# A change to a kernel

A Trainium2 kernel in raw Bass. Each change is traced through the code before it is run; then its result is given, and at the end why.

## The inputs

From the reference program:

~~~python
kernel_name = 'mk_adj_resnorm_d2_adj_64_ac3c1c'
~~~

The reference program's inputs, by name, type and shape:

~~~text
x: float32 [4096, 64]
adj: float32 [4096, 4096]
L0_gnn_W1: float32 [64, 64]
L0_gnn_wih1: float32 [192, 64]
L0_gnn_whh1: float32 [192, 64]
L0_gnn_bih1: float32 [192]
L0_gnn_bhh1: float32 [192]
L0_gnn_W2: float32 [64, 64]
L0_gnn_wih2: float32 [192, 64]
L0_gnn_whh2: float32 [192, 64]
L0_gnn_bih2: float32 [192]
L0_gnn_bhh2: float32 [192]
L1_gnn_weight: float32 [64, 64]
L1_gnn_bias: float32 [64]
~~~

## The kernel

This version passes the check below. Parts that the changes do not touch are left out, as marked.

~~~python
from contextlib import ExitStack
import concourse.bass as bass
from concourse import mybir
F32 = mybir.dt.float32
BF16 = mybir.dt.bfloat16
F16 = mybir.dt.float16
U8 = mybir.dt.uint8
U16 = mybir.dt.uint16
I32 = mybir.dt.int32
ALU = mybir.AluOpType
ACT = mybir.ActivationFunctionType
AX_X = mybir.AxisListType.X
P = 128
N = 4096
D = 64
CW = 512
NCH = N // CW
KT = CW // P
NT = N // P
NP = NT // 2
NQ = NT // 4
PW = 2 * CW
QW = 4 * CW
SLOTS = 8
NEIGH = 100
BIG = 128
CODE_SHIFT = 27
EXP_ONE = 1 << 23
EPS = 1e-5
RSUMS = NT - 2
SET_POOL = 13
ACC_READY = 4
P1_GATES, P1_SIG, P1_T, P1_TANH, P1_H, P1_RELU, P1_NODE, P1_OUT = 0, 1, 2, 3, 4, 5, 5, 6
P2_GATES, P2_SIG, P2_T, P2_TANH, P2_H, P2_RELU, P2_NODE = 1, 2, 3, 4, 5, 6, 7
P2_SQUARE, P2_NORM, P2_X1T, P2_SUP, P2_SPLIT, P2_CENTER = 8, 9, 11, 12, 14, 15
BLOCKS = {0: 0, 2: 1, 4: 2, 6: 3, 8: 4, 10: 5, 12: 6, 13: 7}
LAST_ACT = [(6, 0), (6, 2), (6, 4), (6, 6), (7, 0), (7, 2), (7, 1), (7, 3), (7, 4), (7, 6)]
LAST_DVE = [(6, 7), (6, 1), (6, 3), (6, 5), (7, 5), (7, 7)]
LAST_ACT_STEPS, LAST_DVE_STEPS = [1, 3, 5, 7, 9, 12], [1, 6, 10, 12]
def build(nc, adj_t, x_t, w1, w2, wih1_t, whh1_t, wih2_t, whh2_t, bih1, bhh1, bih2, bhh2,
          weight_t, bias, out, h_dram):
    with ExitStack() as ctx:
        def sb(name, shape, dt):
            return ctx.enter_context(nc.sbuf_tensor(name, shape, dt))
        def sem(name):
            return ctx.enter_context(nc.semaphore(name))
        codes = sb("codes", [P, NCH * NT * CW], U8)
        x_t_sb = codes[0:D, (NCH - 1) * NT * CW:].bitcast(F32)
        stream = sb("stream", [P, SLOTS, PW], F32)
        s_in = sb("s_in", [P, NT * D], F32)
        x1b = s_in
        s_mid = sb("s_mid", [P, NT * D], F32)
        end = s_mid[:, :].rearrange("p (r k d) -> p r k d", k=KT, d=D)
        y, ysq, o_n = end[:, 0:4], end[:, 4:6], end[:, 6:8]
        shared = sb("shared", [P, NCH * CW], F32)
        out_acc = shared[:, :]
# ... lines 57 to 72 left out
        var = sb("var", [P, 4, KT], F32)
        rstd = sb("rstd", [P, 4, KT], F32)
        mhalf = sb("mhalf", [P, KT], F32)
        sup = sb("sup", [P, KT, 2, D], F16)
        w_rz = [sb(f"w_rz{i}", [P, P], F32) for i in range(2)]
        w_n = [sb(f"w_n{i}", [P, P], F32) for i in range(2)]
        w12 = sb("w12", [P, D], F32)
        b_i = sb("b_i", [P, 2], F32)
        b_h = sb("b_h", [P, 2], F32)
        b_rz = sb("b_rz", [P, 2], F32)
        b_n = sb("b_n", [P, 2], F32)
        w_t = sb("w_t", [P, D], F32)
        ones_f = sb("ones_f", [D, P], F32)
        w_max = sb("w_max", [P, 4], F32)
# ... lines 87 to 95 left out
        code_bias = sb("code_bias", [P, 1], F32)
        m_acc, rz_ps, n_ps, spare_ps = [
            ctx.enter_context(nc.psum_tensor(f"bank{i}", [P, CW], F32)) for i in range(4)]
        node_ps = rz_ps
        cnt = [ctx.enter_context(nc.psum_tensor(f"wide{i}", [P, PW], F32)) for i in range(2)]
        out_ps = [cnt[0][:, 0:CW], cnt[1][:, 0:CW], cnt[0][:, CW:PW], cnt[1][:, CW:PW]]
        end_ps = out_ps + [spare_ps, m_acc, n_ps, rz_ps]
        def acc_part(b, part):
            return out_acc[:, b * CW:(b + 1) * CW].rearrange("p (t h d) -> p t h d", h=2, d=D)[
                :, :, part, :]
        def last_w(c, b):
            at = b * NT * CW + (c - (NCH - 2)) * 2 * KT * CW
            return codes[:, at:at + 2 * KT * CW].bitcast(BF16)
        def nodes(ps):
            return ps[:, 0:KT * D].rearrange("p (k d) -> p k d", d=D)
        x_first, x_rest, consts_loaded = sem("x_first"), sem("x_rest"), sem("consts_loaded")
        adj_in = [sem(f"adj_in{i}") for i in range(SLOTS)]
        pair_used, mask_made, rsum_made = sem("pair_used"), sem("mask_made"), sem("rsum_made")
        cnt_done, codes_made = sem("cnt_done"), sem("codes_made")
        xw_done, xw_copied = sem("xw_done"), sem("xw_copied")
        high_copied, low_copied, m_ready = sem("high_copied"), sem("low_copied"), sem("m_ready")
        state_in, rz_done, gates_done = sem("state_in"), sem("rz_done"), sem("gates_done")
        rz_made = sem("rz_made")
        t_made, n_made, d_made, h_made = sem("t_made"), sem("n_made"), sem("d_made"), sem("h_made")
        h_stored, node_done, s_mid_made = sem("h_stored"), sem("node_done"), sem("s_mid_made")
        x_c_in, sq_made, sums_of_sq = sem("x_c_in"), sem("sq_made"), sem("sums_of_sq")
        var_made, rstd_made, x1_made = sem("var_made"), sem("rstd_made"), sem("x1_made")
        xb_made, centred, x1b_made = sem("xb_made"), sem("centred"), sem("x1b_made")
        x1t_done, x1t_copied = sem("x1t_done"), sem("x1t_copied")
        sup_done, sup_high, sup_made = sem("sup_done"), sem("sup_high"), sem("sup_made")
        wexp_made = [sem(f"wexp_made{i}") for i in range(2)]
        last_by_act, last_by_dve = sem("last_by_act"), sem("last_by_dve")
        block_done, acc_added = sem("block_done"), sem("acc_added")
        parts_summed, base_made = sem("parts_summed"), sem("base_made")
        half_made, y_made, o_made = sem("half_made"), sem("y_made"), sem("o_made")
        out_stored = [sem(f"out_stored{i}") for i in range(2)]
        set_pool, set_dve, scale_made = sem("set_pool"), sem("set_dve"), sem("scale_made")
        w_max_made, bound_done = sem("w_max_made"), sem("bound_done")
        w_s_done, w_s_made = sem("w_s_done"), sem("w_s_made")
        block = ctx.enter_context(nc.Block())
        @block.sync
        def _(sp):
            def slot_free(freed, with_mask):
                sp.wait_ge(pair_used, freed)
                if with_mask:
                    sp.wait_ge(mask_made, freed)
            def load(q, src):
                sp.dma_start(stream[:, q % SLOTS, :], src).then_inc(adj_in[q % SLOTS], 16)
            def state(g, src):
                if g is not None:
                    sp.wait_ge(d_made, g)
                sp.dma_start(mx[D:P, :], src).then_inc(state_in, 16)
            def pass1(ic, first):
                for q in range(NP):
                    if not first or q >= SLOTS:
                        slot_free(ic * NP + q - SLOTS + 1, True)
                    if q == NP - 1:
                        state(None if first else 3 * ic - 2, x_t[:, bass.ts(ic, CW)])
                    load(q, adj_t[ic, NP - 1 - q])
                    if first and q == 1:
                        sp.dma_start(x_t_sb[:, 0:N - CW], x_t[:, 0:N - CW]).then_inc(x_rest, 16)
            def pass2(ic, first):
                for q in range(NP):
                    slot_free((NCH + ic) * NP + q - SLOTS + 1, first and q < SLOTS)
                    if q == NP - 1:
                        sp.wait_ge(h_stored, 16 * (ic + 1))
                        state(3 * (NCH + ic) - 2, h_dram[:, bass.ts(ic, CW)])
                        if not first:
                            sp.wait_ge(node_done, NCH + ic)
                        sp.dma_start(h_c[0:D, :], x_t[:, bass.ts(ic, CW)]).then_inc(x_c_in, 16)
                    load(q, adj_t[ic, q])
            sp.dma_start(x_t_sb[:, N - CW:N], x_t[:, N - CW:N]).then_inc(x_first, 16)
            sp.dma_start(w12[0:D, :], w1).then_inc(x_first, 16)
            pass1(0, True)
            with sp.Fori(1, NCH) as ic:
                pass1(ic, False)
            pass2(0, True)
            with sp.Fori(1, NCH) as ic:
                pass2(ic, False)
            for b in range(NCH):
                sp.wait_ge(o_made, b + 1)
                sp.dma_start(out[b], o_n[:, b % 2]).then_inc(out_stored[b % 2], 16)
            for i in range(2):
                sp.wait_ge(out_stored[i], 16 * (NCH // 2))
            sp.wait_ge(h_stored, 16 * NCH)
        @block.tensor
        def _(pe):
            def x_w1(u):
                if u == 0:
                    pe.wait_ge(x_first, 32)
                if u == 1:
                    pe.wait_ge(x_rest, 16)
                if u >= 2:
                    pe.wait_ge(xw_copied, u - 1)
                c = NCH - 1 - u
                for k in range(KT):
                    last = nc.tensor.matmul((rz_ps, n_ps)[u % 2][:, k * D:(k + 1) * D],
                                            x_t_sb[:, (c * KT + k) * P:(c * KT + k + 1) * P],
                                            w12[0:D, :], start=True, stop=True)
                last.then_inc(xw_done, 1)
            def product(ic, q, pair, s, npass):
                pe.wait_ge(adj_in[q % SLOTS],
                           16 * ((ic + npass * NCH) * (NP // SLOTS) + q // SLOTS + 1))
                for u in range(2):
                    t = 2 * pair + u
                    last = nc.tensor.matmul(m_acc[D * u:D * (u + 1), :], s[:, t * D:(t + 1) * D],
                                            stream[:, q % SLOTS, u * CW:(u + 1) * CW],
                                            start=(q == 0), stop=(q == NP - 1))
                last.then_inc(pair_used, 1)
            def counts(ic, qd, early):
                r = qd % 2
                pe.wait_ge(mask_made, ic * NP + 2 * qd + 2)
                m = [masks[:, r * QW + u * CW:r * QW + (u + 1) * CW] for u in range(4)]
                s = [rsums[:, r * QW + u * CW:r * QW + (u + 1) * CW] for u in range(4)]
# ... lines 210 to 212 left out
                for u in (3, 2, 1, 0):
                    if not early and u % 2:
                        pe.wait_ge(codes_made, 2 * (ic * NQ + qd) - (1 if u == 3 else 0))
                    to = cnt[u // 2][:, (u % 2) * CW:(u % 2 + 1) * CW]
                    last = nc.tensor.matmul(to, tri[:, :], m[u], start=True, stop=s[u] is None)
                    if s[u] is not None:
                        last = nc.tensor.matmul(to, neg_ones[:, :], s[u], start=False, stop=True)
                last.then_inc(cnt_done, 1)
            def gates(g, layer, free):
                pe.wait_ge(m_ready, g + 1)
                pe.wait_ge(state_in, 16 * (g + 1))
                for f in free:
                    pe.wait_ge(*f)
                nc.tensor.matmul(rz_ps[:, :], w_rz[layer][:, :], mx[:, :], start=True, stop=True)\
                    .then_inc(rz_done, 1)
                nc.tensor.matmul(n_ps[:, :], w_n[layer][:, :], mx[:, :], start=True, stop=True)\
                    .then_inc(gates_done, 1)
            def node(g, layer):
                pe.wait_ge(h_made, g + 1)
                if layer:
                    pe.wait_ge(x_c_in, 16 * (g - NCH + 1))
                lo, rhs = (D, w12) if layer == 0 else (0, centre)
                for k in range(KT):
                    last = nc.tensor.matmul(node_ps[:, k * D:(k + 1) * D],
                                            h_c[lo:P, k * P:(k + 1) * P], rhs[lo:P, :],
                                            start=True, stop=True)
                last.then_inc(node_done, 1)
            def x1_turn(c):
                pe.wait_ge(x1_made, c + 1)
                for k in range(KT):
                    last = nc.tensor.matmul(node_ps[0:D, k * P:(k + 1) * P], x1[:, k, :],
                                            ident[:, :], start=True, stop=True)
                last.then_inc(x1t_done, 1)
            def support(c):
                pe.wait_ge(x1t_copied, c + 1)
                for k in range(KT):
                    last = nc.tensor.matmul(node_ps[:, k * D:(k + 1) * D],
                                            x1_t[:, k * P:(k + 1) * P], w_s[:, :],
                                            start=True, stop=True)
                last.then_inc(sup_done, 1)
            def share(to, w, start, stop):
                for t in range(KT):
                    for k in range(KT):
                        last = nc.tensor.matmul(to[:, t * P:(t + 1) * P],
                                                w[:, k * CW + t * P:k * CW + (t + 1) * P],
                                                sup[:, k, :, :], start=start and t + k == 0,
                                                stop=stop and t + k == 2 * KT - 2)
                return last
            def product_block(c, b):
                if b == 0:
                    pe.wait_ge(sup_made, c + 1)
                pe.wait_ge(wexp_made[b % 2], c * (NCH // 2) + b // 2 + 1)
                pe.wait_ge(acc_added, c * NCH + b - 3 + ACC_READY)
                share(out_ps[b % 4], wexp[:, b % 2, :], True, True).then_inc(block_done, 1)
            def last_block(c, b, to, start, stop):
                if (c, b) in LAST_ACT:
                    pe.wait_ge(last_by_act, LAST_ACT.index((c, b)) + 1)
                else:
                    pe.wait_ge(last_by_dve, LAST_DVE.index((c, b)) + 1)
                return share(to, last_w(c, b), start, stop)
            def m_acc_free(g):
                pe.wait_ge(high_copied, g)
                pe.wait_ge(low_copied, g)
            def pass1(ic, first, second=False):
                for qd in range(NQ):
                    if qd == 0 and not first:
                        m_acc_free(ic)
                    if first:
                        pe.wait_ge(xw_copied, qd + 1)
                    for q in (2 * qd, 2 * qd + 1):
                        product(ic, q, NP - 1 - q, s_in, 0)
                    if first and qd < NQ - 1:
                        x_w1(qd + 1)
                    if first and qd == 5:
                        pe.wait_ge(w_max_made, 1)
                        nc.tensor.matmul(spare_ps[:, 0:1], ones_f[:, :], w_max[0:D, 0:1],
                                         start=True, stop=True).then_inc(bound_done, 1)
                    if qd > 0:
                        counts(ic, qd - 1, first and qd == 1)
                    elif not first:
                        counts(ic - 1, NQ - 1, False)
                    if not first:
                        if qd == P1_GATES:
                            gates(ic - 1, 0, [] if second else
                                  [(h_made, ic - 1), (s_mid_made, ic - 1)])
                        if qd == P1_NODE:
                            node(ic - 1, 0)
            x_w1(0)
            pe.wait_ge(set_pool, SET_POOL)
            pass1(0, True)
            pe.wait_ge(scale_made, 1)
            nc.tensor.matmul(spare_ps[0:D, 0:D], w_t[0:D, :], centre_s[0:D, :], start=True,
                             stop=True).then_inc(w_s_done, 1)
            pass1(1, False, True)
            with pe.Fori(2, NCH) as ic:
                pass1(ic, False)
            def pass2(ic, deferred):
                g = NCH + ic - 1
                for q in range(NP):
                    if deferred >= 2 and q in BLOCKS:
                        product_block(ic - 2, BLOCKS[q])
                    if q == 0:
                        m_acc_free(NCH + ic)
                        if deferred == 0:
                            pe.wait_ge(s_mid_made, NCH - 1)
                    if deferred == 0 and q == NP - KT // 2:
                        pe.wait_ge(s_mid_made, NCH)
                    product(ic, q, q, s_mid, 1)
                    if deferred == 0 and q == 0:
                        counts(NCH - 1, NQ - 1, False)
                    if q == P2_GATES:
                        gates(g, 1 if deferred else 0,
                              [(h_made, g), (sup_made, ic - 1) if deferred >= 2 else
                               (s_mid_made, NCH - 1 + deferred)])
                    if q == P2_NODE:
                        node(g, 1 if deferred else 0)
                    if deferred:
                        if q == P2_X1T:
                            x1_turn(ic - 1)
                        if q == P2_SUP:
                            support(ic - 1)
            pass2(0, 0)
            pass2(1, 1)
            pe.wait_ge(codes_made, 2 * NCH * NQ)
            with pe.Fori(2, NCH - 1) as ic:
                pass2(ic, 2)
            pass2(NCH - 1, 3)
            c, g = NCH - 2, 2 * NCH - 1
            pe.wait_ge(sup_made, c + 1)
            last_block(c, 7, spare_ps, True, True).then_inc(block_done, 1)
            gates(g, 1, [(h_made, g)])
            for b in range(4):
                pe.wait_ge(acc_added, c * NCH + b - 3 + ACC_READY)
                last_block(c, b, end_ps[b], True, False)
            m_acc_free(g + 1)
            last_block(c, 5, end_ps[5], True, False)
            pe.wait_ge(acc_added, c * NCH + 1 + ACC_READY)
            last_block(c, 4, end_ps[4], True, False)
            pe.wait_ge(t_made, 2 * (g + 1))
            last_block(c, 6, end_ps[6], True, False)
            node(g, 1)
            x1_turn(NCH - 1)
            support(NCH - 1)
            pe.wait_ge(sup_made, NCH)
            for b in range(NCH):
                last_block(NCH - 1, b, end_ps[b], b == NCH - 1, True).then_inc(block_done, 1)
        @block.scalar
        def _(act):
            act.dma_start(w12[D:P, :], w2).then_inc(consts_loaded, 16)
            for half in range(2):
                act.dma_start(w_t[half * D:(half + 1) * D, :], weight_t).then_inc(consts_loaded, 16)
            act.wait_ge(set_pool, SET_POOL)
            for i, (wih, whh, bi, bh) in enumerate(((wih1_t, whh1_t, bih1, bhh1),
                                                    (wih2_t, whh2_t, bih2, bhh2))):
                act.dma_start(w_rz[i][0:D, :], wih[:, 0:P]).then_inc(consts_loaded, 16)
                act.dma_start(w_rz[i][D:P, :], whh[:, 0:P]).then_inc(consts_loaded, 16)
                act.dma_start(w_n[i][0:D, D:P], wih[:, P:3 * D]).then_inc(consts_loaded, 16)
                act.dma_start(w_n[i][D:P, 0:D], whh[:, P:3 * D]).then_inc(consts_loaded, 16)
                act.dma_start(b_i[:, i:i + 1], bi[0:P, :]).then_inc(consts_loaded, 16)
                act.dma_start(b_h[:, i:i + 1], bh[0:P, :]).then_inc(consts_loaded, 16)
                act.dma_start(b_n[0:D, i:i + 1], bh[P:3 * D, :]).then_inc(consts_loaded, 16)
                act.dma_start(b_n[D:P, i:i + 1], bi[P:3 * D, :]).then_inc(consts_loaded, 16)
            act.dma_start(bias_b[:, :, :], bias).then_inc(consts_loaded, 16)
            def code(ic, qd):
                act.wait_ge(cnt_done, ic * NQ + qd + 1)
                for w in (1, 0):
                    at = (NQ - 1 - qd) * QW + w * PW
                    nc.scalar.activation(codes[:, bass.ds(ic * (NT * CW) + at, PW)], cnt[w][:, :],
                                         ACT.Relu, bias=code_bias[:, :]).then_inc(codes_made, 1)
            def high(g, first):
                act.wait_ge(pair_used, (g + 1) * NP)
                if not first:
                    act.wait_ge(m_ready, g)
                nc.scalar.activation(m_high, m_acc[D:P, :], ACT.Copy).then_inc(high_copied, 1)
            def sigmoids(g, layer, first):
                act.wait_ge(rz_done, g + 1)
                if not first:
                    act.wait_ge(d_made, 3 * g)
                nc.scalar.activation(rz[:, :], rz_ps[:, :], ACT.Sigmoid,
                                     bias=b_rz[:, layer:layer + 1]).then_inc(rz_made, 1)
            def tanh(g, layer):
                act.wait_ge(t_made, 2 * (g + 1))
                nc.scalar.activation(n_g, t_n, ACT.Tanh,
                                     bias=b_n[D:P, layer:layer + 1]).then_inc(n_made, 1)
            def relu(g, first, stored=None, store_to=None):
                act.wait_ge(d_made, 3 * (g + 1))
                if not first:
                    act.wait_ge(node_done, g)
                if stored is not None:
                    act.wait_ge(h_stored, stored)
                nc.scalar.activation(h_c[D:P, :], t_n, ACT.Relu).then_inc(h_made, 1)
                if store_to is not None:
                    act.wait_ge(h_made, g + 1)
                    act.dma_start(store_to, h_c[D:P, :]).then_inc(h_stored, 16)
            def square(c, first):
                act.wait_ge(node_done, NCH + c + 1)
                if not first:
                    act.wait_ge(sums_of_sq, c)
                nc.scalar.activation(sq[:, :, :], nodes(node_ps), ACT.Square).then_inc(sq_made, 1)
            def x1_turned(c):
                act.wait_ge(x1t_done, c + 1)
                nc.scalar.activation(x1_t, node_ps[0:D, :], ACT.Copy).then_inc(x1t_copied, 1)
            def split_high(c, first):
                act.wait_ge(sup_done, c + 1)
                if not first and c < NCH - 1:
                    act.wait_ge(block_done, c * NCH)
                nc.scalar.activation(sup[:, :, 0, :], nodes(node_ps), ACT.Copy)\
                    .then_inc(sup_high, 1)
            def expand(c, b, early=False):
                if not early:
                    act.wait_ge(block_done, c * NCH + b - 1)
                nc.scalar.activation(wexp[:, b % 2, :].bitcast(U16),
                                     codes[:, bass.ds(c * (KT * CW) + b * NT * CW, KT * CW)],
                                     ACT.Copy, scale=float(P)).then_inc(wexp_made[0], 1)
            def expand_last(n):
                c, b = LAST_ACT[n]
                at = c * KT * CW + b * NT * CW
                nc.scalar.activation(last_w(c, b).bitcast(U16), codes[:, at:at + KT * CW],
                                     ACT.Copy, scale=float(P)).then_inc(last_by_act, 1)
            def pass1(ic, first, second=False):
                for qd in range(NQ):
                    if not first and qd == 0:
                        high(ic - 1, second)
                        code(ic - 1, NQ - 2)
                    elif not first and qd == 1:
                        code(ic - 1, NQ - 1)
                    elif qd > 1:
                        code(ic, qd - 2)
                    if not first:
                        if qd == P1_SIG:
                            sigmoids(ic - 1, 0, second)
                        if qd == P1_TANH:
                            tanh(ic - 1, 0)
                        if qd == P1_RELU:
                            relu(ic - 1, second, None if second else 16 * (ic - 1),
                                 h_dram[:, bass.ts(ic - 1, CW)])
            pass1(0, True)
            act.wait_ge(set_dve, 3)
            pass1(1, False, True)
            with act.Fori(2, NCH) as ic:
                pass1(ic, False)
            def pass2(ic, deferred):
                g = NCH + ic - 1
                layer = 1 if deferred else 0
                for q in range(NP):
                    if q == 0:
                        high(g, False)
                        if deferred == 0:
                            code(NCH - 1, NQ - 2)
                            code(NCH - 1, NQ - 1)
                    if q == P2_SIG:
                        sigmoids(g, layer, False)
                    if q == P2_TANH:
                        tanh(g, layer)
                    if q == P2_RELU:
                        if deferred == 0:
                            relu(g, False, 16 * (NCH - 1), h_dram[:, bass.ts(NCH - 1, CW)])
                        else:
                            relu(g, False, 16 * NCH if deferred == 1 else None)
                    if deferred:
                        if q == P2_SQUARE:
                            square(ic - 1, deferred == 1)
                        if q == P2_X1T:
                            x1_turned(ic - 1)
                        if q == P2_SPLIT:
                            split_high(ic - 1, deferred == 1)
                    if deferred >= 2 and q in BLOCKS and BLOCKS[q] % 2 and BLOCKS[q] < NCH - 1:
                        expand(ic - 2, BLOCKS[q] + 1)
                    if deferred == 3 and q in LAST_ACT_STEPS:
                        expand_last(LAST_ACT_STEPS.index(q))
                if deferred in (1, 2):
                    expand(ic - 1, 0, deferred == 1)
            pass2(0, 0)
            pass2(1, 1)
            with act.Fori(2, NCH - 1) as ic:
                pass2(ic, 2)
            pass2(NCH - 1, 3)
            g = 2 * NCH - 1
            high(g, False)
            sigmoids(g, 1, False)
            expand_last(6)
            tanh(g, 1)
            expand_last(7)
            relu(g, False)
            square(NCH - 1, False)
            expand_last(8)
            x1_turned(NCH - 1)
            split_high(NCH - 1, False)
            expand_last(9)
            for i in range(NCH + 2):
                if i < NCH:
                    act.wait_ge(y_made, i + 1)
                    if i >= 2:
                        act.wait_ge(sums_of_sq, NCH + i - 1)
                    nc.scalar.activation(ysq[:, i % 2], y[:, i % 4], ACT.Square)\
                        .then_inc(sq_made, 1)
                if i >= 2:
                    b = i - 2
                    act.wait_ge(rstd_made, NCH + b + 1)
                    if b >= 2:
                        act.wait_ge(out_stored[b % 2], 16 * (b // 2))
                    for k in range(KT):
                        last = nc.scalar.activation(o_n[:, b % 2, k, :], y[:, b % 4, k, :],
                                                    ACT.Copy, scale=rstd[:, b % 4, k:k + 1])
                    last.then_inc(o_made, 1)
        @block.gpsimd
        def _(pool):
            for i in range(2):
                nc.gpsimd.memset(w_n[i][:, :], 0.0).then_inc(set_pool, 1)
            nc.gpsimd.memset(ident[:, :], 0.0).then_inc(set_pool, 1)
            nc.gpsimd.memset(tri[:, :], -1.0).then_inc(set_pool, 1)
            nc.gpsimd.memset(neg_ones[:, :], -1.0).then_inc(set_pool, 1)
            nc.gpsimd.memset(code_bias[:, :], float(NEIGH - BIG)).then_inc(set_pool, 1)
            nc.gpsimd.memset(mhalf[:, :], -0.5).then_inc(set_pool, 1)
            nc.gpsimd.memset(centre[:, :], -1.0 / D).then_inc(set_pool, 1)
            pool.wait_ge(set_pool, 8)
            nc.gpsimd.affine_select(out=ident[:, :], in_=ident[:, :], compare_op=ALU.not_equal,
                                    fill=1.0, base=0, pattern=[[-1, P]],
                                    channel_multiplier=1).then_inc(set_pool, 1)
            nc.gpsimd.affine_select(out=tri[:, :], in_=tri[:, :], compare_op=ALU.is_gt, fill=0.0,
                                    base=0, pattern=[[-1, P]], channel_multiplier=1)\
                .then_inc(set_pool, 1)
            pool.wait_ge(set_pool, 10)
            nc.gpsimd.affine_select(out=tri[:, :], in_=tri[:, :], compare_op=ALU.not_equal,
                                    fill=float(BIG), base=0, pattern=[[-1, P]],
                                    channel_multiplier=1).then_inc(set_pool, 1)
            nc.gpsimd.memset(stat[:, :, :], 0.0).then_inc(set_pool, 1)
            nc.gpsimd.memset(ones_f[:, :], 1.0).then_inc(set_pool, 1)
            pool.wait_ge(cnt_done, NCH * NQ)
            pool.wait_ge(rsum_made, NCH * RSUMS)
            nc.gpsimd.memset(out_acc, 0.0).then_inc(acc_added, ACC_READY)
            def to_rstd(c, r):
                pool.wait_ge(var_made, c + 1)
                nc.gpsimd.tensor_tensor(rstd[:, r, :], var[:, r, :], mhalf[:, :], ALU.pow)\
                    .then_inc(rstd_made, 1)
            def add_bias(c):
                pool.wait_ge(x1_made, c + 1)
                nc.gpsimd.tensor_tensor(xb[:, :, :], x1[:, :, :], bias_b[:, :, :], ALU.add)\
                    .then_inc(xb_made, 1)
            to_rstd(0, 0)
            add_bias(0)
            with pool.Fori(1, NCH - 1) as c:
                to_rstd(c, 0)
                pool.wait_ge(x1b_made, c)
                add_bias(c)
            for b in range(NCH):
                pool.wait_ge(acc_added, (NCH - 2) * NCH + (b == NCH - 1) + ACC_READY)
                nc.gpsimd.tensor_tensor(acc_part(b, 0), acc_part(b, 0), acc_part(b, 1), ALU.add)\
                    .then_inc(parts_summed, 1)
            to_rstd(NCH - 1, 0)
            pool.wait_ge(x1b_made, NCH - 1)
            add_bias(NCH - 1)
            for b in range(NCH):
                to_rstd(NCH + b, b % 4)
        @block.vector
        def _(dve):
            def xw_copy(u):
                c = NCH - 1 - u
                dve.wait_ge(xw_done, u + 1)
                nc.vector.tensor_copy(s_in[:, c * KT * D:(c + 1) * KT * D],
                                      (rz_ps, n_ps)[u % 2][:, 0:KT * D]).then_inc(xw_copied, 1)
            def weight_max():
                dve.wait_ge(consts_loaded, 16 * 20)
                nc.vector.tensor_reduce(w_max[:, 0:1], w_t[:, :], AX_X, ALU.max,
                                        apply_absolute_value=True).then_inc(w_max_made, 1)
            def constants():
                dve.wait_ge(bound_done, 1)
# ... lines 580 to 597 left out
                nc.vector.tensor_scalar(centre_s[:, :], centre[:, :], w_max[:, 3:4], 2.0 ** 7,
                                        ALU.mult, ALU.mult).then_inc(scale_made, 1)
                nc.vector.tensor_scalar(unscale[:, :], w_max[:, 2:3], 2.0 ** (CODE_SHIFT - 7),
                                        None, ALU.mult).then_inc(set_dve, 1)
            def mask(ic, q, early):
                dve.wait_ge(adj_in[q % SLOTS], 16 * (ic * (NP // SLOTS) + q // SLOTS + 1))
                if not early and q % 2 == 0:
                    dve.wait_ge(cnt_done, ic * NQ + q // 2 - 1)
                at = (q // 2 % 2) * QW + (1 - q % 2) * PW
                nc.vector.tensor_scalar(masks[:, at:at + PW], stream[:, q % SLOTS, :],
                                        0.0, None, ALU.not_equal).then_inc(mask_made, 1)
            def running_sums(ic, qd):
# ... lines 610 to 619 left out
                for k, (to, a, c) in enumerate(steps):
                    if qd or k:
                        dve.wait_ge(rsum_made, n + k)
                    if k == (1 if qd else 0):
                        dve.wait_ge(mask_made, ic * NP + 2 * qd + 2)
                    nc.vector.tensor_tensor(to, a, c, ALU.add).then_inc(rsum_made, 1)
            def low(g, first):
                dve.wait_ge(pair_used, (g + 1) * NP)
                if not first:
                    dve.wait_ge(gates_done, g)
                nc.vector.tensor_copy(mx[0:D, :], m_acc[0:D, :]).then_inc(low_copied, 1)
            def add_halves(g):
                dve.wait_ge(low_copied, g + 1)
                dve.wait_ge(high_copied, g + 1)
                nc.vector.tensor_tensor(mx[0:D, :], mx[0:D, :], m_high, ALU.add)\
                    .then_inc(m_ready, 1)
            def n_input(g, layer, first):
                dve.wait_ge(rz_made, g + 1)
                dve.wait_ge(gates_done, g + 1)
                if not first:
                    dve.wait_ge(h_made, g)
                nc.vector.scalar_tensor_tensor(t_n, n_ps[0:D, :], b_n[0:D, layer:layer + 1],
                                               rz[0:D, :], ALU.add, ALU.mult).then_inc(t_made, 1)
                dve.wait_ge(t_made, 2 * g + 1)
                nc.vector.tensor_tensor(t_n, t_n, n_ps[D:P, :], ALU.add).then_inc(t_made, 1)
            def new_h(g):
                dve.wait_ge(n_made, g + 1)
                nc.vector.tensor_tensor(t_n, mx[D:P, :], n_g, ALU.subtract).then_inc(d_made, 1)
                dve.wait_ge(d_made, 3 * g + 1)
                nc.vector.tensor_tensor(t_n, t_n, rz[D:P, :], ALU.mult).then_inc(d_made, 1)
                dve.wait_ge(d_made, 3 * g + 2)
                nc.vector.tensor_tensor(t_n, t_n, n_g, ALU.add).then_inc(d_made, 1)
            def to_s_mid(c):
                dve.wait_ge(node_done, c + 1)
                nc.vector.tensor_copy(s_mid[:, bass.ts(c, KT * D)], node_ps[:, 0:KT * D])\
                    .then_inc(s_mid_made, 1)
            def pass1(ic, first, second=False):
                for qd in range(NQ):
                    for q in (2 * qd, 2 * qd + 1):
                        mask(ic, q, first and qd < 2)
                        if not first and q == 0:
                            add_halves(ic - 1)
                    if qd == NQ - 1:
                        low(ic, first)
                    if first and qd < NQ - 1:
                        xw_copy(qd + 1)
                    running_sums(ic, qd)
                    if first and qd == 4:
                        weight_max()
                    if first and qd == 6:
                        constants()
                    if not first:
                        if qd == P1_T:
                            n_input(ic - 1, 0, second)
                        if qd == P1_H:
                            new_h(ic - 1)
                        if qd == P1_OUT:
                            to_s_mid(ic - 1)
# ... lines 678 to 684 left out
            def sum_squares(n, r, src):
                dve.wait_ge(sq_made, n + 1)
                nc.vector.tensor_reduce(stat[:, r, :], src, AX_X, ALU.add).then_inc(sums_of_sq, 1)
            def add_eps(n, r):
                dve.wait_ge(sums_of_sq, n + 1)
                nc.vector.tensor_scalar(var[:, r, :], stat[:, r, :], 1.0 / D, EPS,
                                        ALU.mult, ALU.add).then_inc(var_made, 1)
            def variance(n, r, src):
                sum_squares(n, r, src)
                add_eps(n, r)
            def norm(c, first):
                variance(c, 0, sq[:, :, :])
                dve.wait_ge(rstd_made, c + 1)
                if not first:
                    dve.wait_ge(xb_made, c)
                    dve.wait_ge(x1t_done, c)
                nc.vector.tensor_tensor(x1[:, :, :], nodes(node_ps),
                                        rstd[:, 0, :].unsqueeze(2).to_broadcast([P, KT, D]),
                                        ALU.mult).then_inc(x1_made, 1)
            def centre_x1b(c):
                dve.wait_ge(xb_made, c + 1)
                nc.vector.tensor_reduce(stat[:, 1, :], xb[:, :, :], AX_X, ALU.add)\
                    .then_inc(centred, 1)
                dve.wait_ge(centred, 2 * c + 1)
                nc.vector.tensor_scalar(stat[:, 2, :], stat[:, 1, :], -1.0 / D, None, ALU.mult)\
                    .then_inc(centred, 1)
                dve.wait_ge(centred, 2 * c + 2)
                nc.vector.tensor_tensor(
                    x1b[:, bass.ts(c, KT * D)].rearrange("p (k d) -> p k d", d=D), xb[:, :, :],
                    stat[:, 2, :].unsqueeze(2).to_broadcast([P, KT, D]), ALU.add)\
                    .then_inc(x1b_made, 1)
            def split_low(c):
                dve.wait_ge(sup_high, c + 1)
                nc.vector.tensor_tensor(sup[:, :, 1, :], nodes(node_ps), sup[:, :, 0, :],
                                        ALU.subtract).then_inc(sup_made, 1)
            def expand(c, b):
                nc.vector.tensor_scalar(wexp[:, b % 2, :].bitcast(U16),
                                        codes[:, bass.ds(c * (KT * CW) + b * NT * CW, KT * CW)],
                                        float(P), None, ALU.mult).then_inc(wexp_made[1], 1)
            def expand_last(n):
                c, b = LAST_DVE[n]
                at = c * KT * CW + b * NT * CW
                nc.vector.tensor_scalar(last_w(c, b).bitcast(U16), codes[:, at:at + KT * CW],
                                        float(P), None, ALU.mult).then_inc(last_by_dve, 1)
            def accumulate(c, b):
                dve.wait_ge(block_done, c * NCH + b + 1)
                at = out_acc[:, b * CW:(b + 1) * CW]
                nc.vector.tensor_tensor(at, out_ps[b % 4], at, ALU.add).then_inc(acc_added, 1)
            def pass2(ic, deferred):
                g = NCH + ic - 1
                layer = 1 if deferred else 0
                for q in range(NP):
                    if q == 0:
                        if deferred:
                            low(g, False)
                        add_halves(g)
                    if q == P2_T:
                        n_input(g, layer, False)
                    if q == P2_H:
                        new_h(g)
                    if deferred == 0 and q == P2_NODE:
                        to_s_mid(NCH - 1)
                    if deferred and q == P2_NORM:
                        norm(ic - 1, deferred == 1)
                    if deferred and q == P2_SPLIT:
                        split_low(ic - 1)
                    if deferred and q == P2_CENTER:
                        centre_x1b(ic - 1)
                    if deferred >= 2 and q in BLOCKS:
                        if BLOCKS[q] % 2 == 0:
                            expand(ic - 2, BLOCKS[q] + 1)
                        accumulate(ic - 2, BLOCKS[q])
                    if deferred == 3 and q in LAST_DVE_STEPS:
                        expand_last(LAST_DVE_STEPS.index(q))
                if deferred == 1:
                    dve.wait_ge(acc_added, ACC_READY)
            pass2(0, 0)
            pass2(1, 1)
# ... lines 763 to 765 left out
            def x1b_nodes(b):
                return x1b[:, b * KT * D:(b + 1) * KT * D].rearrange("p (k d) -> p k d", d=D)
            def base(b):
                dve.wait_ge(parts_summed, b + 1)
                dve.wait_ge(x1b_made, b + 1)
                nc.vector.scalar_tensor_tensor(x1b_nodes(b), acc_part(b, 0), unscale[:, 0:1],
                                               x1b_nodes(b), ALU.mult, ALU.add)\
                    .then_inc(base_made, 1)
            g = 2 * NCH - 1
            low(g, False)
            add_halves(g)
            dve.wait_ge(block_done, (NCH - 2) * NCH + 1)
            at = out_acc[:, (NCH - 1) * CW:NCH * CW]
            nc.vector.tensor_tensor(at, spare_ps[:, :], at, ALU.add).then_inc(acc_added, 1)
            base(0)
            n_input(g, 1, False)
# ... lines 782 to 787 left out
            base(3)
            dve.wait_ge(rstd_made, NCH)
            nc.vector.tensor_tensor(x1[:, :, :], nodes(node_ps),
                                    rstd[:, 0, :].unsqueeze(2).to_broadcast([P, KT, D]),
                                    ALU.mult).then_inc(x1_made, 1)
            for b in (4, 5, 6):
                base(b)
            split_low(NCH - 1)
            centre_x1b(NCH - 1)
            base(7)
            def end_part(b, part):
                return end_ps[b][:, :].rearrange("p (t h d) -> p t h d", h=2, d=D)[:, :, part, :]
            for i in range(NCH + 1):
                if i < NCH:
                    dve.wait_ge(block_done, (NCH - 2) * NCH + i + 2)
                    dve.wait_ge(base_made, NCH)
                    nc.vector.scalar_tensor_tensor(x1b_nodes(i), end_part(i, 0), unscale[:, 0:1],
                                                   x1b_nodes(i), ALU.mult, ALU.add)\
                        .then_inc(half_made, 1)
                if i >= 1:
                    sum_squares(NCH + i - 1, (i - 1) % 4, ysq[:, (i - 1) % 2])
                if i < NCH:
                    dve.wait_ge(half_made, i + 1)
                    if i >= 4:
                        dve.wait_ge(o_made, i - 3)
                    nc.vector.scalar_tensor_tensor(y[:, i % 4], end_part(i, 1), unscale[:, 0:1],
                                                   x1b_nodes(i), ALU.mult, ALU.add)\
                        .then_inc(y_made, 1)
                if i >= 1:
                    add_eps(NCH + i - 1, (i - 1) % 4)
def kernel(x, adj, L0_gnn_W1, L0_gnn_wih1, L0_gnn_whh1, L0_gnn_bih1, L0_gnn_bhh1, L0_gnn_W2,
           L0_gnn_wih2, L0_gnn_whh2, L0_gnn_bih2, L0_gnn_bhh2, L1_gnn_weight, L1_gnn_bias):
    import numpy as np
    import concourse.bacc as bacc
    from concourse.bass_utils import run_bass_kernel_spmd
    adj_t = np.ascontiguousarray(
        np.asarray(adj).reshape(NCH, CW, NP, 2, P).transpose(0, 2, 4, 3, 1)).reshape(NCH, NP, P, PW)
    arrays = {
        "adj_t": adj_t,
        "x_t": np.ascontiguousarray(np.asarray(x).T),
        "w1": np.ascontiguousarray(L0_gnn_W1),
        "w2": np.ascontiguousarray(L0_gnn_W2),
        "wih1_t": np.ascontiguousarray(np.asarray(L0_gnn_wih1).T),
        "whh1_t": np.ascontiguousarray(np.asarray(L0_gnn_whh1).T),
        "wih2_t": np.ascontiguousarray(np.asarray(L0_gnn_wih2).T),
        "whh2_t": np.ascontiguousarray(np.asarray(L0_gnn_whh2).T),
        "bih1": np.ascontiguousarray(L0_gnn_bih1).reshape(3 * D, 1),
        "bhh1": np.ascontiguousarray(L0_gnn_bhh1).reshape(3 * D, 1),
        "bih2": np.ascontiguousarray(L0_gnn_bih2).reshape(3 * D, 1),
        "bhh2": np.ascontiguousarray(L0_gnn_bhh2).reshape(3 * D, 1),
        "weight_t": np.ascontiguousarray(np.asarray(L1_gnn_weight).T),
        "bias": np.ascontiguousarray(L1_gnn_bias).reshape(1, D),
    }
    nc = bacc.Bacc("TRN2", target_bir_lowering=False, num_devices=1, dynamic_dma_scratch_size=1024)
    aps = {name: nc.dram_tensor(f"in_{name}", a.shape, mybir.dt.from_np(a.dtype),
                                kind="ExternalInput").ap() for name, a in arrays.items()}
    out = nc.dram_tensor("out_nodes", (N, D), F32, kind="ExternalOutput").ap()
    h_dram = nc.dram_tensor("h_dram", (D, N), F32, kind="Internal").ap()
    aps["bias"] = aps["bias"].unsqueeze(1).to_broadcast([P, KT, D])
    build(nc, out=out.rearrange("(c k p) d -> c p k d", k=KT, p=P), h_dram=h_dram, **aps)
    r = run_bass_kernel_spmd(nc, [{f"in_{name}": a for name, a in arrays.items()}], core_ids=[0])
    return r.results[0]["out_nodes"]
~~~

## The check

Each version is built for the chip and then run in the instruction-level simulator with its race detector on. The run must end, and the outputs must be finite and agree with the reference within bounds. A version can fail by a data race, a semaphore race, a deadlock, NaN or inf, wrong values, a read of memory that it has not written, or a refusal by the build. The simulator fills memory that was never written with NaN and refuses most reads of bytes that still belong to an earlier tile.

## Change 1, to the kernel above

~~~diff
--- before.py
+++ after.py
@@ -37,6 +37,7 @@
 LAST_ACT = [(6, 0), (6, 2), (6, 4), (6, 6), (7, 0), (7, 2), (7, 1), (7, 3), (7, 4), (7, 6)]
 LAST_DVE = [(6, 7), (6, 1), (6, 3), (6, 5), (7, 5), (7, 7)]
 LAST_ACT_STEPS, LAST_DVE_STEPS = [1, 3, 5, 7, 9, 12], [1, 6, 10, 12]
+BY_ACT = 5
 def build(nc, adj_t, x_t, w1, w2, wih1_t, whh1_t, wih2_t, whh2_t, bih1, bhh1, bih2, bhh2,
           weight_t, bias, out, h_dram):
     with ExitStack() as ctx:
@@ -108,7 +109,8 @@
             return codes[:, at:at + 2 * KT * CW].bitcast(BF16)
         def nodes(ps):
             return ps[:, 0:KT * D].rearrange("p (k d) -> p k d", d=D)
-        x_first, x_rest, consts_loaded = sem("x_first"), sem("x_rest"), sem("consts_loaded")
+        x_in = [sem(f"x_in{i}") for i in range(NCH)]
+        w1_in, consts_loaded = sem("w1_in"), sem("consts_loaded")
         adj_in = [sem(f"adj_in{i}") for i in range(SLOTS)]
         pair_used, mask_made, rsum_made = sem("pair_used"), sem("mask_made"), sem("rsum_made")
         cnt_done, codes_made = sem("cnt_done"), sem("codes_made")
@@ -127,7 +129,8 @@
         last_by_act, last_by_dve = sem("last_by_act"), sem("last_by_dve")
         block_done, acc_added = sem("block_done"), sem("acc_added")
         parts_summed, base_made = sem("parts_summed"), sem("base_made")
-        half_made, y_made, o_made = sem("half_made"), sem("y_made"), sem("o_made")
+        half_made, y_made = sem("half_made"), sem("y_made")
+        o_by_act, o_by_dve = sem("o_by_act"), sem("o_by_dve")
         out_stored = [sem(f"out_stored{i}") for i in range(2)]
         set_pool, set_dve, scale_made = sem("set_pool"), sem("set_dve"), sem("scale_made")
         w_max_made, bound_done = sem("w_max_made"), sem("bound_done")
@@ -141,6 +144,9 @@
                     sp.wait_ge(mask_made, freed)
             def load(q, src):
                 sp.dma_start(stream[:, q % SLOTS, :], src).then_inc(adj_in[q % SLOTS], 16)
+            def load_x(u):
+                at = slice(N - (u + 1) * CW, N - u * CW)
+                sp.dma_start(x_t_sb[:, at], x_t[:, at]).then_inc(x_in[u], 16)
             def state(g, src):
                 if g is not None:
                     sp.wait_ge(d_made, g)
@@ -152,8 +158,8 @@
                     if q == NP - 1:
                         state(None if first else 3 * ic - 2, x_t[:, bass.ts(ic, CW)])
                     load(q, adj_t[ic, NP - 1 - q])
-                    if first and q == 1:
-                        sp.dma_start(x_t_sb[:, 0:N - CW], x_t[:, 0:N - CW]).then_inc(x_rest, 16)
+                    if first and q % 2 and q < NP - 1:
+                        load_x((q + 1) // 2)
             def pass2(ic, first):
                 for q in range(NP):
                     slot_free((NCH + ic) * NP + q - SLOTS + 1, first and q < SLOTS)
@@ -164,8 +170,8 @@
                             sp.wait_ge(node_done, NCH + ic)
                         sp.dma_start(h_c[0:D, :], x_t[:, bass.ts(ic, CW)]).then_inc(x_c_in, 16)
                     load(q, adj_t[ic, q])
-            sp.dma_start(x_t_sb[:, N - CW:N], x_t[:, N - CW:N]).then_inc(x_first, 16)
-            sp.dma_start(w12[0:D, :], w1).then_inc(x_first, 16)
+            sp.dma_start(w12[0:D, :], w1).then_inc(w1_in, 16)
+            load_x(0)
             pass1(0, True)
             with sp.Fori(1, NCH) as ic:
                 pass1(ic, False)
@@ -173,7 +179,10 @@
             with sp.Fori(1, NCH) as ic:
                 pass2(ic, False)
             for b in range(NCH):
-                sp.wait_ge(o_made, b + 1)
+                if b < BY_ACT:
+                    sp.wait_ge(o_by_act, b + 1)
+                else:
+                    sp.wait_ge(o_by_dve, b + 1 - BY_ACT)
                 sp.dma_start(out[b], o_n[:, b % 2]).then_inc(out_stored[b % 2], 16)
             for i in range(2):
                 sp.wait_ge(out_stored[i], 16 * (NCH // 2))
@@ -181,10 +190,9 @@
         @block.tensor
         def _(pe):
             def x_w1(u):
+                pe.wait_ge(x_in[u], 16)
                 if u == 0:
-                    pe.wait_ge(x_first, 32)
-                if u == 1:
-                    pe.wait_ge(x_rest, 16)
+                    pe.wait_ge(w1_in, 16)
                 if u >= 2:
                     pe.wait_ge(xw_copied, u - 1)
                 c = NCH - 1 - u
@@ -344,23 +352,20 @@
             for b in range(4):
                 pe.wait_ge(acc_added, c * NCH + b - 3 + ACC_READY)
                 last_block(c, b, end_ps[b], True, False)
+            node(g, 1)
+            pe.wait_ge(acc_added, c * NCH + 1 + ACC_READY)
+            last_block(c, 4, end_ps[4], True, False)
             m_acc_free(g + 1)
             last_block(c, 5, end_ps[5], True, False)
-            pe.wait_ge(acc_added, c * NCH + 1 + ACC_READY)
-            last_block(c, 4, end_ps[4], True, False)
+            x1_turn(NCH - 1)
             pe.wait_ge(t_made, 2 * (g + 1))
             last_block(c, 6, end_ps[6], True, False)
-            node(g, 1)
-            x1_turn(NCH - 1)
             support(NCH - 1)
             pe.wait_ge(sup_made, NCH)
             for b in range(NCH):
                 last_block(NCH - 1, b, end_ps[b], b == NCH - 1, True).then_inc(block_done, 1)
         @block.scalar
         def _(act):
-            act.dma_start(w12[D:P, :], w2).then_inc(consts_loaded, 16)
-            for half in range(2):
-                act.dma_start(w_t[half * D:(half + 1) * D, :], weight_t).then_inc(consts_loaded, 16)
             act.wait_ge(set_pool, SET_POOL)
             for i, (wih, whh, bi, bh) in enumerate(((wih1_t, whh1_t, bih1, bhh1),
                                                     (wih2_t, whh2_t, bih2, bhh2))):
@@ -372,6 +377,9 @@
                 act.dma_start(b_h[:, i:i + 1], bh[0:P, :]).then_inc(consts_loaded, 16)
                 act.dma_start(b_n[0:D, i:i + 1], bh[P:3 * D, :]).then_inc(consts_loaded, 16)
                 act.dma_start(b_n[D:P, i:i + 1], bi[P:3 * D, :]).then_inc(consts_loaded, 16)
+            act.dma_start(w12[D:P, :], w2).then_inc(consts_loaded, 16)
+            for half in range(2):
+                act.dma_start(w_t[half * D:(half + 1) * D, :], weight_t).then_inc(consts_loaded, 16)
             act.dma_start(bias_b[:, :, :], bias).then_inc(consts_loaded, 16)
             def code(ic, qd):
                 act.wait_ge(cnt_done, ic * NQ + qd + 1)
@@ -476,8 +484,9 @@
                             x1_turned(ic - 1)
                         if q == P2_SPLIT:
                             split_high(ic - 1, deferred == 1)
-                    if deferred >= 2 and q in BLOCKS and BLOCKS[q] % 2 and BLOCKS[q] < NCH - 1:
-                        expand(ic - 2, BLOCKS[q] + 1)
+                    b = BLOCKS.get(q + 1, 0)
+                    if deferred >= 2 and b % 2 and b < NCH - 1:
+                        expand(ic - 2, b + 1)
                     if deferred == 3 and q in LAST_ACT_STEPS:
                         expand_last(LAST_ACT_STEPS.index(q))
                 if deferred in (1, 2):
@@ -499,22 +508,20 @@
             x1_turned(NCH - 1)
             split_high(NCH - 1, False)
             expand_last(9)
-            for i in range(NCH + 2):
-                if i < NCH:
-                    act.wait_ge(y_made, i + 1)
-                    if i >= 2:
-                        act.wait_ge(sums_of_sq, NCH + i - 1)
-                    nc.scalar.activation(ysq[:, i % 2], y[:, i % 4], ACT.Square)\
-                        .then_inc(sq_made, 1)
+            for i in range(NCH):
+                act.wait_ge(y_made, i + 1)
                 if i >= 2:
-                    b = i - 2
+                    act.wait_ge(sums_of_sq, NCH + i - 1)
+                nc.scalar.activation(ysq[:, i % 2], y[:, i % 4], ACT.Square).then_inc(sq_made, 1)
+                b = i - 3
+                if b >= 0:
                     act.wait_ge(rstd_made, NCH + b + 1)
                     if b >= 2:
                         act.wait_ge(out_stored[b % 2], 16 * (b // 2))
                     for k in range(KT):
                         last = nc.scalar.activation(o_n[:, b % 2, k, :], y[:, b % 4, k, :],
                                                     ACT.Copy, scale=rstd[:, b % 4, k:k + 1])
-                    last.then_inc(o_made, 1)
+                    last.then_inc(o_by_act, 1)
         @block.gpsimd
         def _(pool):
             for i in range(2):
@@ -809,12 +816,18 @@
                 if i < NCH:
                     dve.wait_ge(half_made, i + 1)
                     if i >= 4:
-                        dve.wait_ge(o_made, i - 3)
+                        dve.wait_ge(o_by_act, i - 3)
                     nc.vector.scalar_tensor_tensor(y[:, i % 4], end_part(i, 1), unscale[:, 0:1],
                                                    x1b_nodes(i), ALU.mult, ALU.add)\
                         .then_inc(y_made, 1)
                 if i >= 1:
                     add_eps(NCH + i - 1, (i - 1) % 4)
+            for b in range(BY_ACT, NCH):
+                dve.wait_ge(rstd_made, NCH + b + 1)
+                dve.wait_ge(out_stored[b % 2], 16 * (b // 2))
+                nc.vector.tensor_tensor(o_n[:, b % 2], y[:, b % 4],
+                                        rstd[:, b % 4, :].unsqueeze(2).to_broadcast([P, KT, D]),
+                                        ALU.mult).then_inc(o_by_dve, 1)
 def kernel(x, adj, L0_gnn_W1, L0_gnn_wih1, L0_gnn_whh1, L0_gnn_bih1, L0_gnn_bhh1, L0_gnn_W2,
            L0_gnn_wih2, L0_gnn_whh2, L0_gnn_bih2, L0_gnn_bhh2, L1_gnn_weight, L1_gnn_bias):
     import numpy as np
~~~

### Trace

1. The hunks, in diff order.
 - `BY_ACT = 5` is added.
 - `x_first` and `x_rest` become `x_in[0..7]` and `w1_in`. `o_made` splits into `o_by_act` and `o_by_dve`.
 - SP: `load_x(u)` fills one 512-column piece of `x_t_sb`, and the store loop picks a semaphore by `b`.
 - PE: `x_w1` waits on `x_in[u]`. In the tail, `node`, block 4 and `x1_turn` move earlier.
 - ACT: the `w2` and `weight_t` DMAs move later, `expand` moves one q earlier, and the output loop makes only b = 0..4.
 - DVE: the y wait is renamed, and a new loop writes `o_n` for b = 5..7.

2. Coverage of x. `at = slice(N - (u + 1) * CW, N - u * CW)` gives 3584:4096 at u=0, 2048:2560 at u=3 and 0:512 at u=7. SP issues u=0 first. In `pass1(0, True)`, `first and q % 2 and q < NP - 1` takes q=1,3,...,13, so u=1..7. PE calls `x_w1(0)`, then `x_w1(qd + 1)` for qd=0..6. It reads chunk c=7-u, columns (7-u)*512 onwards, which is exactly piece u. Each `x_in[u]` has one DMA and reaches 16 once.

3. Can the paced loads deadlock? Piece u is issued at q=2u-1, behind `slot_free(q - 7)` when q≥8. For u=7, q=13 needs `pair_used` and `mask_made` ≥6. PE wants piece 7 at qd=6, after products 12 and 13. Product 13 needs that same slot's load, issued just before the piece. The first six products need only chunks 7, 6 and 5, from x_w1(0..2). For u=5, q=9 needs a count of 2. No cycle exists.

4. Does anything else touch `x_t_sb` too early? It aliases codes chunk 7, 16384 bytes per partition. `code(7, ...)` writes it only after `cnt_done` from PE, which has waited for all eight pieces and issued the x matmuls earlier. The Trainium skill says matmuls complete in program order. `w12[0:D]` is guarded by `w1_in` ≥16 in the first call.

5. Constants. The ACT DMAs number 16 in the layer loop, plus `w2`, two `weight_t` and `bias`, which is 20. `weight_max` waits for `16 * 20`, so their order is immaterial to it. ACT first waits for `SET_POOL` = 13. Pool posts 8 memsets, 2 selects, 1 select and 2 memsets = 13, none needing ACT. The body of `constants` is left out in part; nothing is inferred from it.

6. ACT expansion. `BLOCKS.get(q + 1, 0)` is odd and below 7 at q=1 (b=1), q=5 (b=3) and q=9 (b=5), giving expand 2, 4 and 6. Key 13 gives 7 and is excluded. Expand(c,2) waits for `block_done` ≥8c+1, block 0, which PE issues at q=0. Expand 4 waits for 8c+3, block 2 at PE q=4; its `wexp_made[0]` input came from ACT q=1. Expand 6 waits for 8c+5, block 4 at PE q=8, fed at ACT q=5.

7. Does that move block an activation PE needs first? At q=1 ACT waits before sigmoids, and block 0 precedes gates on PE. At q=5 tanh is already issued and relu follows; PE reaches block 2 before node at q=7. At q=9 square is already issued at q=8. PE block 4 needs `acc_added` ≥8c+5, meaning one accumulated block of c, which DVE does at q=0. The slot 0 buffer is overwritten only after block b-2 is done. All of this closes.

8. PE tail, `node(g, 1)` moved up, g=15. It waits for `h_made` ≥16 and `x_c_in` ≥128. The h chain is gates, sigmoid, two t steps, tanh, `new_h` and relu. PE issues gates before this wait. DVE's printed prefix needs `block_done` ≥49, supplied by `last_block(c, 7, ...)` before gates. `base(0)` needs `parts_summed`, and Pool waits there for `acc_added` ≥52. That count is 4 plus six chunks of 8, already met. Lines 782 to 787 are left out; no PE increment after gates and before node existed in either version except node's own, so the earlier node does not withhold a signal from them.

9. Banks in that tail. `node_ps` is rz_ps. By h_made, sigmoid has finished reading it. Block 4 goes to spare_ps behind `acc_added` ≥48+1+4=53, the add that read spare_ps. Block 5 goes to m_acc behind `m_acc_free(16)`. Block 6 goes to n_ps behind `t_made` ≥32. None of these is rz_ps, so square and the DVE multiply may read rz_ps meanwhile. Their open `stop=False` groups sit in separate banks; the Trainium skill's page on PSUM says a first matmul clears bits only in its own bank, so node and x1_turn destroy no partial sum.

10. `x1_turn(7)` now precedes block 6. Its `x1_made` ≥8 follows the rstd chain and the DVE read of rz_ps, and its rstd chain needs node and square, both earlier. Could support data be overwritten before block 6? `split_high(7)` has no `block_done` wait but waits for `sup_done`. `support(7)` remains after every chunk-6 `last_block`, so PE order closes it. The final block 7 writes rz_ps only after `sup_made` ≥8, when split_low has read it.

11. ACT output loop. At i=3 it squares y3 and makes b=0. At i=5, b=2 waits for `out_stored[0]` ≥16. At i=7, b=4 waits for ≥32. Five increments reach `o_by_act`=5. DVE at i=4 waits for 1, which ACT makes after square 3, needing `y_made` 4, `sums_of_sq` 10 and `rstd_made` 9, from DVE iterations 3, 2 and 1. At i=7 DVE waits for 4, from ACT i=6: rstd 12 comes from DVE iteration 4. No circular wait arises.

12. Slot reuse. y4 replaces y0 after `o_by_act` 1; y7 replaces y3 after 4. Rstd slot 3 for b=7 is triggered by add_eps at i=8, after the wait for 4, so b=3's scale read is finished. Ysq pairs remain protected by `sums_of_sq`.

13. New DVE instructions. b=5 waits for `rstd_made` ≥14 and `out_stored[1]` ≥32 (stores 1 and 3). b=6 waits for 15 and `out_stored[0]` ≥48, including store 4. b=7 waits for 16 and ≥48, where store 5 needs `o_by_dve` 1, already posted. Operands are SBUF fp32 [P,4,64], with rstd broadcast over d; both inputs start at partition 0. VectorE can multiply them.

14. Is the same-engine read of y safe without a `y_made` wait? The Trainium skill warns that program order alone gives stale VectorE reads. For y7, ACT waits for `y_made` ≥8 before square, posting `sq_made` 16, and DVE waits for 16 in `sum_squares(15, ...)` at i=8. The y5 and y6 chains are the same, so the writes are complete.

15. Store semaphore ordering. Store 2 is issued only after `o_by_act` 3, whose producer waited for store 0; stores 4, 6 and 3, 5, 7 chain likewise. No two DMAs overlap on one `out_stored` semaphore. Each ends at 64, matching SP's last waits.

16. No fault is found. The riskiest access is the DVE read of `y[:, b % 4]` and write of `o_n`; `dve.wait_ge(sq_made, n + 1)` and `dve.wait_ge(out_stored[b % 2], 16 * (b // 2))` close it. The forecast is a pass, with residual doubt on unprinted lines.

Verdict before the run: it passes the check (chance of passing: 93 in 100).

### Result

The version passed the check.

## Why change 1 passed

A near version failed with a semaphore race:

~~~text
SemaphoreRace: DVE (I-3396) increments semaphore 156:o_made from 5 to 6 and is not ordered after SP (I-456)'s wait for it >= 5, which can be met by Activation (I-2419) (incremented it to 5) and also by this update: on hardware the wait may pass after either.
~~~

From that version to this one (the hunks that bear on the fault; 8 others are left out):

~~~diff
--- before.py
+++ after.py
@@ -38,4 +38,5 @@
 LAST_DVE = [(6, 7), (6, 1), (6, 3), (6, 5), (7, 5), (7, 7)]
 LAST_ACT_STEPS, LAST_DVE_STEPS = [1, 3, 5, 7, 9, 12], [1, 6, 10, 12]
+BY_ACT = 5
 def build(nc, adj_t, x_t, w1, w2, wih1_t, whh1_t, wih2_t, whh2_t, bih1, bhh1, bih2, bhh2,
           weight_t, bias, out, h_dram):
@@ -128,5 +130,6 @@
         block_done, acc_added = sem("block_done"), sem("acc_added")
         parts_summed, base_made = sem("parts_summed"), sem("base_made")
-        half_made, y_made, o_made = sem("half_made"), sem("y_made"), sem("o_made")
+        half_made, y_made = sem("half_made"), sem("y_made")
+        o_by_act, o_by_dve = sem("o_by_act"), sem("o_by_dve")
         out_stored = [sem(f"out_stored{i}") for i in range(2)]
         set_pool, set_dve, scale_made = sem("set_pool"), sem("set_dve"), sem("scale_made")
@@ -174,5 +180,8 @@
                 pass2(ic, False)
             for b in range(NCH):
-                sp.wait_ge(o_made, b + 1)
+                if b < BY_ACT:
+                    sp.wait_ge(o_by_act, b + 1)
+                else:
+                    sp.wait_ge(o_by_dve, b + 1 - BY_ACT)
                 sp.dma_start(out[b], o_n[:, b % 2]).then_inc(out_stored[b % 2], 16)
             for i in range(2):
@@ -516,5 +522,5 @@
                         last = nc.scalar.activation(o_n[:, b % 2, k, :], y[:, b % 4, k, :],
                                                     ACT.Copy, scale=rstd[:, b % 4, k:k + 1])
-                    last.then_inc(o_made, 1)
+                    last.then_inc(o_by_act, 1)
         @block.gpsimd
         def _(pool):
@@ -811,5 +817,5 @@
                     dve.wait_ge(half_made, i + 1)
                     if i >= 4:
-                        dve.wait_ge(o_made, i - 3)
+                        dve.wait_ge(o_by_act, i - 3)
                     nc.vector.scalar_tensor_tensor(y[:, i % 4], end_part(i, 1), unscale[:, 0:1],
                                                    x1b_nodes(i), ALU.mult, ALU.add)\
@@ -817,10 +823,10 @@
                 if i >= 1:
                     add_eps(NCH + i - 1, (i - 1) % 4)
-            for b in range(NCH - 3, NCH):
+            for b in range(BY_ACT, NCH):
                 dve.wait_ge(rstd_made, NCH + b + 1)
                 dve.wait_ge(out_stored[b % 2], 16 * (b // 2))
                 nc.vector.tensor_tensor(o_n[:, b % 2], y[:, b % 4],
                                         rstd[:, b % 4, :].unsqueeze(2).to_broadcast([P, KT, D]),
-                                        ALU.mult).then_inc(o_made, 1)
+                                        ALU.mult).then_inc(o_by_dve, 1)
 def kernel(x, adj, L0_gnn_W1, L0_gnn_wih1, L0_gnn_whh1, L0_gnn_bih1, L0_gnn_bhh1, L0_gnn_W2,
            L0_gnn_wih2, L0_gnn_whh2, L0_gnn_bih2, L0_gnn_bhh2, L1_gnn_weight, L1_gnn_bias):
~~~

The riskiest place is the output tail, where ACT makes `o_n` for b = 0 to 4 and DVE for b = 5 to 7. DVE's b = 5 waits only for `rstd_made` ≥ 14 and `out_stored[1]` ≥ 32 (stores 1 and 3). Its last wait on ACT's output count is for 4, at i = 7. Nothing orders it after ACT's b = 4.

The near version let both engines increment `o_made`. SP's wait for 5, guarding store 4, could then be met by DVE's b = 5 increment instead of ACT's b = 4. The message names exactly this: Activation (I-2419) makes 5, DVE (I-3396) goes from 5 to 6, unordered after SP (I-456)'s wait. Store 4 could then read `o_n[:, 0]` too early (not run).

Here `last.then_inc(o_by_act, 1)` and `.then_inc(o_by_dve, 1)` give each count one producer engine. SP takes `sp.wait_ge(o_by_act, b + 1)` up to 5, then `sp.wait_ge(o_by_dve, b + 1 - BY_ACT)` from 1 to 3, so no other engine's increment can stand in. The rule comes from the message; the missing order comes from the code. Reuse of the `o_n` slots is held separately by the `out_stored` waits.

On a chip. No chip run of this version is shown, and a pass in the simulator leaves that open.

The trace in hindsight. The forecast was right. Steps 11 and 13 come nearest to deciding it: they count five increments on `o_by_act` and have the first DVE output post `o_by_dve` 1. They prove progress and slot reuse, but the trace does not say that a shared count would let DVE's b = 5 stand in for ACT's b = 4, which is what the split prevents. Step 16 names the y read and the `o_n` write as riskiest and misses this. The result settles the doubts about the earlier PE `node` and `x1_turn` and the earlier `expand` as far as the check goes. Steps 5 and 8 touch left-out lines, and step 8 argues around them from the PE order.

To carry over. When output work is split between two engines that have no order between them, check whether a consumer's wait on a shared count can be met by the other engine's increment. Separate counts with one producer engine each close that, while buffer reuse needs its own check.
